# A change to a kernel

A Trainium2 kernel in Tile. Each change is traced through the code before it is run; then its result is given, and at the end why.

## The inputs

From the reference program:

~~~python
kernel_name = 'mk_decoder_preln_d2_seqx_r8_1fea44'
~~~

The reference program's inputs, by name, type and shape:

~~~text
x: float32 [4, 256, 256]
ctx_1024: float32 [4, 256, 128]
L0_attn_Wq: float32 [256, 256]
L0_attn_Wk: float32 [64, 256]
L0_attn_Wv: float32 [64, 256]
L0_attn_Wo: float32 [256, 256]
L0_xattn_in_proj_w: float32 [256, 128]
L0_xattn_conv_w: float32 [256, 1, 4]
L0_xattn_conv_b: float32 [256]
L0_xattn_x_proj_w: float32 [40, 256]
L0_xattn_dt_proj_w: float32 [256, 8]
L0_xattn_dt_proj_b: float32 [256]
L0_xattn_A_log: float32 [256, 16]
L0_xattn_D: float32 [256]
L0_ffn_gate_w: float32 [704, 256]
L0_ffn_up_w: float32 [704, 256]
L0_ffn_down_w: float32 [256, 704]
L0_ffn_gate_s: float32 [704]
L0_ffn_up_s: float32 [704]
L0_ffn_down_s: float32 [256]
L1_attn_w_qkv: float32 [3072, 256]
L1_attn_w_o: float32 [256, 2048]
L1_attn_qn_g: float32 [128]
L1_attn_qn_b: float32 [128]
L1_attn_kn_g: float32 [128]
L1_attn_kn_b: float32 [128]
L1_xattn_in_proj_w: float32 [256, 128]
L1_xattn_conv_w: float32 [256, 4]
L1_xattn_conv_b: float32 [256]
L1_xattn_x_proj_w: float32 [40, 256]
L1_xattn_dt_proj_w: float32 [256, 8]
L1_xattn_dt_proj_b: float32 [256]
L1_xattn_A_log: float32 [256, 16]
L1_xattn_D: float32 [256]
L1_ffn_Wr: float32 [32, 256]
L1_ffn_br: float32 [32]
L1_ffn_W1: float32 [32, 128, 256]
L1_ffn_W2: float32 [32, 256, 128]
L1_ffn_Ws1: float32 [256, 256]
L1_ffn_Ws2: float32 [256, 256]
~~~

## The kernel

This version passes the check below. Parts that the changes do not touch are left out, as marked.

~~~python
import itertools
import math
from contextlib import ExitStack, nullcontext
import concourse.bass as bass
import concourse.tile as tile
from concourse import mybir
from concourse.masks import make_identity
from concourse._compat import with_exitstack
F32 = mybir.dt.float32
I32 = mybir.dt.int32
AF = mybir.ActivationFunctionType
ALU = mybir.AluOpType
AX = mybir.AxisListType
P = 128
B, S, HID = 4, 256, 256
NT = B * S // P
TOK = B * S
M_CONVB, M_DTB, M_D, M_ALOG, M_COLS = 0, 2, 4, 6, 38
P_GATES, P_UPS, P_COLS = 2 * M_COLS, 2 * M_COLS + 6, 2 * M_COLS + 12
R_DOWNS, R_BR, R_QG, R_QB, R_KG, R_KB, R_CONV, R_COLS = 0, 256, 288, 416, 544, 672, 800, 2848
C_COS0, C_SIN0, C_MASK0, C_COS1, C_SIN1, C_MASK1, C_COLS = 0, 64, 128, 512, 768, 1024, 1408
INTER = 704
NIC = 6
NH1, NKV1, D1 = 16, 4, 128
NE, EM = 32, 128
NEG = -1.0e30
SOFTCAP = 30.0
E_LOW = math.exp(-SOFTCAP)
# ... lines 29 to 56 left out
):
    nc = tc.nc
    mm = nc.tensor.matmul
    cpool = ctx.enter_context(tc.tile_pool(name="cpool", bufs=1))
    small = ctx.enter_context(tc.tile_pool(name="small", bufs=4))
    work = ctx.enter_context(tc.tile_pool(name="work", bufs=2))
    def ps(pool):
        return pool.tile([P, 512], F32, tag="ps", name="ps")
    def psum_pools(stack, **bufs):
        return [
            stack.enter_context(tc.tile_pool(name=n, bufs=k, space=bass.MemoryType.PSUM))
            for n, k in bufs.items()
        ]
    x = cpool.tile([P, NT, HID], F32, name="x")
    x_tok = x_in.rearrange("(t p) d -> p t d", p=P)
    cst1 = cpool.tile([P, C_COLS - C_COS1], F32, name="cst1")
    row = cpool.tile([P, R_CONV - R_BR], F32, name="row")
    wqkv1 = cpool.tile([P, 2, 3072], F32, name="wqkv1")
    ident = cpool.tile([P, P], F32, name="ident")
    make_identity(nc, ident)
    nhalf = cpool.tile([P, 24], F32, name="nhalf")
    nc.gpsimd.memset(nhalf, -0.5)
    dpool = ctx.enter_context(tc.tile_pool(name="dpool", bufs=1, space=bass.MemoryType.DRAM))
    for b in range(B):
        nc.sync.dma_start(out=x[:, 2 * b : 2 * b + 2, :], in_=x_tok[:, 2 * b : 2 * b + 2, :])
    def rsqrt_steps(v, n):
        r_, t_ = [small.tile([P, n], F32, tag=f"rs_{k}{n}", name=f"rs_{k}", bufs=1) for k in "rt"]
        nc.vector.tensor_scalar(
            r_.bitcast(I32), v.bitcast(I32), -0.5, float(0x5F3759DF), ALU.mult, ALU.add
        )
        for _ in range(3):
            nc.vector.tensor_mul(t_, v, r_)
            nc.vector.scalar_tensor_tensor(t_, t_, -0.5, r_, ALU.mult, ALU.mult)
            nc.vector.scalar_tensor_tensor(r_, t_, 1.5, r_, ALU.add, ALU.mult)
        return r_
    def ln_stats(srcs):
        n = len(srcs)
        mv = small.tile([P, n, 2], F32, tag="ln_mv", name="ln_mv")
        for i, s in enumerate(srcs):
            st = small.tile([P, 6], F32, tag="ln_st", name="ln_st")
            nc.vector.bn_stats(st, s)
            nc.vector.bn_aggr(mv[:, i, :], st)
        rs = small.tile([P, n], F32, tag="ln_rs", name="ln_rs")
        nc.vector.tensor_scalar(rs, mv[:, :, 1], 1e-5, None, ALU.add)
        nc.gpsimd.tensor_tensor(rs, rs, nhalf[:, 0:n], ALU.pow)
        return mv, rs
    def ln_transposed(b, dst, pool):
        mv, rs = ln_stats([x[:, 2 * b + c, :] for c in range(2)])
        nb = small.tile([P, 2], F32, tag="l_nb", name="l_nb")
        nc.vector.scalar_tensor_tensor(nb, mv[:, :, 0], -1.0, rs, ALU.mult, ALU.mult)
        pt = ps(pool)
        for c in range(2):
            xn = work.tile([P, HID], F32, tag="xn", name="xn")
            nc.scalar.activation(
                xn, x[:, 2 * b + c, :], AF.Identity, bias=nb[:, c : c + 1], scale=rs[:, c : c + 1]
            )
            for f in range(2):
                nc.tensor.transpose(
                    pt[:, f * 256 + c * P : f * 256 + (c + 1) * P], xn[:, f * P : (f + 1) * P], ident
                )
        nc.scalar.copy(dst, pt.rearrange("p (f t) -> p f t", f=2))
    front = ctx.enter_context(tc.tile_pool(name="front", bufs=1))
    scan = ctx.enter_context(tc.tile_pool(name="scan", bufs=3))
    y_of = {}
    def tmp(name):
        return front.tile([P, 512], F32, tag="tmp", name=name, bufs=4)
    def mamba_front(l, bp, pool):
        taps, xproj, dtproj = mw[l]
        o = l * M_COLS
        u = front.tile([P, 2, 512], F32, tag="u", name="u")
        dt = front.tile([P, 2, 512], F32, tag=f"dt{bp}", name="dt")
        du = front.tile([P, 2, 512], F32, tag=f"du{bp}", name="du")
        y = front.tile([P, 2, 512], F32, tag=f"y{bp}", name="y")
        xdbl = front.tile([40, 512], F32, tag="xdbl", name="xdbl")
        negA = front.tile([P, 32], F32, tag="negA", name="negA", bufs=2)
        bc = dpool.tile([32, 512], F32, name=f"bc{l}{bp}")
        for c in range(2):
            pi = ps(pool)
            for k in range(4):
                mm(
                    pi.rearrange("p (b t) -> p b t", b=2),
                    lhsT=taps[:, k, c * P : (c + 1) * P],
                    rhs=ctxT[:, 2 * bp : 2 * bp + 2, k : k + S],
                    start=(k == 0),
                    stop=(k == 3),
                )
            nc.scalar.activation(
                u[:, c, :],
                pi,
                AF.Silu,
                bias=par[:, o + M_CONVB + c : o + M_CONVB + c + 1],
            )
        px = ps(pool)
        for c in range(2):
            mm(px[0:40, :], lhsT=xproj[:, c, :], rhs=u[:, c, :], start=(c == 0), stop=(c == 1))
        nc.scalar.copy(xdbl, px[0:40, :])
        nc.sync.dma_start(out=bc, in_=xdbl[8:40, :])
        nc.scalar.activation(negA, par[:, o + M_ALOG : o + M_ALOG + 32], AF.Exp)
        nc.vector.tensor_scalar(negA, negA, 1e-25, -1.0, ALU.max, ALU.mult)
        for c in range(2):
            bias = par[:, o + M_DTB + c : o + M_DTB + c + 1]
            pd = ps(pool)
            mm(pd, lhsT=dtproj[:, c * P : (c + 1) * P], rhs=xdbl[0:8, :], start=True, stop=True)
            z = dt[:, c, :]
            nc.scalar.activation(z, pd, AF.Softplus, bias=bias)
            nc.vector.tensor_mul(du[:, c, :], z, u[:, c, :])
            nc.gpsimd.memset(z.rearrange("p (s t) -> p s t", s=2)[:, :, 0:1], 1e28)
            nc.scalar.activation(
                y[:, c, :], u[:, c, :], AF.Copy, scale=par[:, o + M_D + c : o + M_D + c + 1]
            )
        y_of[l, bp] = y
        return dt, du, y, negA, bc
    def mamba_scan(parts, psd, psy=None):
        dt, du, y, negA, bc = parts
        def row_of(r, name):
            t_ = scan.tile([P, 512], F32, tag=name, name=name)
            nc.sync.dma_start(out=t_, in_=bc[r : r + 1, :].to_broadcast([P, 512]))
            return t_
        def state(n, c, bt, ct):
            a = c * 16 + n
            h = psd.tile([P, 512], F32, tag="ps", name="h")
            nc.scalar.activation(h, dt[:, c, :], AF.Exp, scale=negA[:, a : a + 1])
            db = scan.tile([P, 512], F32, tag="db", name="db")
            nc.gpsimd.tensor_mul(db, bt, du[:, c, :])
            nc.vector.tensor_tensor_scan(h, h, db, 0.0, ALU.mult, ALU.add)
            hc = scan.tile([P, 512], F32, tag="hc", name="hc")
            nc.vector.tensor_mul(hc, h, ct)
            return hc
        if psy is None:
            for n in range(16):
                bt, ct = row_of(n, "bt"), row_of(16 + n, "ct")
                for c in range(2):
                    nc.gpsimd.tensor_add(y[:, c, :], y[:, c, :], state(n, c, bt, ct))
                yield
            return
        for c in range(2):
            yp = ps(psy)
            for n in range(16):
                hc = state(n, c, row_of(n, "bt"), row_of(16 + n, "ct"))
                if n % 2 == 0:
                    mm(yp, lhsT=ident, rhs=hc, start=(n == 0), stop=(n == 14))
                else:
                    nc.gpsimd.tensor_add(y[:, c, :], y[:, c, :], hc)
                    yield
            nc.vector.tensor_add(y[:, c, :], y[:, c, :], yp)
    def run(gen, steps=99, later=0):
        tc.cur_priority += later
        for _ in range(steps):
            if next(gen, "end") == "end":
                break
        tc.cur_priority -= later
    def mamba_gate(l, b, pool):
        mv, rs = ln_stats([x[:, 2 * b + c, :] for c in range(2)])
        nb = small.tile([P, 2], F32, tag="g_nb", name="g_nb")
        nc.vector.scalar_tensor_tensor(nb, mv[:, :, 0], -1.0, rs, ALU.mult, ALU.mult)
        pt = ps(pool)
        for c in range(2):
            sz = work.tile([P, S], F32, tag="sz", name="sz")
            nc.scalar.activation(
                sz, x[:, 2 * b + c, :], AF.Silu, bias=nb[:, c : c + 1], scale=rs[:, c : c + 1]
            )
            yg = work.tile([P, S], F32, tag="yg", name="yg")
            nc.vector.tensor_mul(yg, y_of[l, b // 2][:, c, (b % 2) * S : (b % 2 + 1) * S], sz)
            for lh in range(2):
                nc.tensor.transpose(
                    pt[:, lh * 256 + c * P : lh * 256 + (c + 1) * P],
                    yg[:, lh * P : (lh + 1) * P],
                    ident,
                )
        xb = x[:, 2 * b : 2 * b + 2, :]
        nc.vector.tensor_add(xb, xb, pt.rearrange("p (t d) -> p t d", t=2))
    stage_a = ctx.enter_context(ExitStack())
    mp = stage_a.enter_context(tc.tile_pool(name="mp", bufs=1))
    par = mp.tile([P, P_COLS], F32, name="par")
    ctxT = mp.tile([P, B, S + 3], F32, name="ctxT")
# ... lines 232 to 234 left out
    mw = []
    for l, (i_, x_, d_) in enumerate(
        ((m0_inproj, m0_xproj, m0_dtproj), (m1_inproj, m1_xproj, m1_dtproj))
    ):
        inproj = mp.tile([P, 256], F32, name="inproj")
        taps = mp.tile([P, 4, 256], F32, name="taps")
        xproj = mp.tile([P, 2, 40], F32, name="xproj")
        dtproj = mp.tile([8, 256], F32, name="dtproj")
        nc.scalar.dma_start(out=inproj, in_=i_)
        src = rows[:, R_CONV + 1024 * l : R_CONV + 1024 * (l + 1)].to_broadcast([P, 1024])
        nc.scalar.dma_start(out=taps, in_=src.rearrange("p (k e) -> p k e", k=4))
        nc.scalar.dma_start(out=xproj, in_=x_)
        nc.scalar.dma_start(out=dtproj, in_=d_)
        (nc.vector if l == 0 else nc.gpsimd).tensor_mul(
            taps, taps, inproj.unsqueeze(1).to_broadcast([P, 4, 256])
        )
        mw.append((taps, xproj, dtproj))
    pa, pb, pc, psd, psy, pf = psum_pools(stage_a, pa=1, pb=2, pc=1, psd=2, psy=1, pf=1)
    with ExitStack() as ph:
        wp = ph.enter_context(tc.tile_pool(name="a0w", bufs=1))
        ap = ph.enter_context(tc.tile_pool(name="a0", bufs=2))
        cst = wp.tile([P, C_COS1], F32, name="cst0")
        nc.scalar.dma_start(out=cst, in_=consts[:, 0:C_COS1])
        wqkv0 = wp.tile([P, 2, 384], F32, name="wqkv0")
        nc.sync.dma_start(out=wqkv0, in_=wqkv0_in)
        wo0 = wp.tile([P, 2, HID], F32, name="wo0")
        nc.sync.dma_start(out=wo0, in_=wo0_in)
        e_low = wp.tile([P, P], F32, name="e_low")
        nc.gpsimd.memset(e_low, E_LOW)
        far = wp.tile([P, 384], F32, name="far")
        nc.vector.tensor_scalar(far, cst[:, C_MASK0 : C_MASK0 + 384], 1.0, 500.0, ALU.subtract, ALU.mult)
        def head0(b):
            xnT = work.tile([P, 2, S], F32, tag="xnT", name="xnT")
            ln_transposed(b, xnT, pa)
            r = ap.tile([P, 2, 12, 32], F32, tag="r", name="r")
            rr = ap.tile([P, 2, 10, 32], F32, tag="rr", name="rr")
            for c in range(2):
                pq = ps(pa)
                for f in range(2):
                    mm(
                        pq[:, 0:384],
                        lhsT=xnT[:, f, c * P : (c + 1) * P],
                        rhs=wqkv0[:, f, :],
                        start=(f == 0),
                        stop=(f == 1),
                    )
                cos = cst[:, C_COS0 + 32 * c : C_COS0 + 32 * c + 32]
                sin = cst[:, C_SIN0 + 32 * c : C_SIN0 + 32 * c + 32]
                q3 = pq[:, 0:320].rearrange("p (h d) -> p h d", d=32)
                nc.vector.tensor_mul(r[:, c, 0:10, :], q3, cos.unsqueeze(1).to_broadcast([P, 10, 32]))
                nc.vector.tensor_mul(
                    rr[:, c].rearrange("p h (two d) -> p h two d", two=2),
                    pq[:, 0:320].rearrange("p (h two d) -> p h two d", two=2, d=16)[:, :, ::-1, :],
                    sin.rearrange("p (two d) -> p two d", two=2).unsqueeze(1).to_broadcast([P, 10, 2, 16]),
                )
                nc.scalar.copy(
                    r[:, c, 10:12, :], pq[:, 320:384].rearrange("p (h d) -> p h d", d=32)
                )
            nc.vector.tensor_add(r[:, :, 0:10, :], r[:, :, 0:10, :], rr)
            rf = r.rearrange("p c h d -> p (c h) d")
            mean = small.tile([P, 24], F32, tag="a0_mean", name="a0_mean")
            nc.vector.tensor_reduce(mean, rf, AX.X, ALU.add)
            nc.vector.scalar_tensor_tensor(
                rf, mean.unsqueeze(2).to_broadcast([P, 24, 32]), -1.0 / 32, rf, ALU.mult, ALU.add
            )
            sq = ap.tile([P, 24, 32], F32, tag="sq", name="sq")
            nc.scalar.activation(sq, rf, AF.Square)
            rs = small.tile([P, 2, 12], F32, tag="a0_rs", name="a0_rs")
            rs24 = rs.rearrange("p c h -> p (c h)")
            nc.vector.tensor_reduce(rs24, sq, AX.X, ALU.add)
            nc.vector.tensor_scalar(rs24, rs24, 1.0 / 32, 1e-6, ALU.mult, ALU.add)
            rs = rsqrt_steps(rs24, 24).rearrange("p (c h) -> p c h", c=2)
            qn = ap.tile([P, 2, 8, 32], F32, tag="qn", name="qn")
            krep = ap.tile([P, 2, 2, 4, 32], F32, tag="krep", name="krep")
            vn = ap.tile([P, 2, 2, 33], F32, tag="vn", name="vn")
            nc.gpsimd.memset(vn[:, :, :, 32:33], 1.0)
            nc.vector.tensor_mul(
                qn, r[:, :, 0:8, :], rs[:, :, 0:8].unsqueeze(3).to_broadcast([P, 2, 8, 32])
            )
            nc.vector.tensor_mul(
                vn[:, :, :, 0:32], r[:, :, 10:12, :], rs[:, :, 10:12].unsqueeze(3).to_broadcast([P, 2, 2, 32])
            )
            for c in range(2):
                nc.vector.tensor_mul(
                    krep[:, c],
                    r[:, c, 8:10, :].unsqueeze(2).to_broadcast([P, 2, 4, 32]),
                    rs[:, c, 8:10].unsqueeze(2).unsqueeze(3).to_broadcast([P, 2, 4, 32]),
                )
            return qn, krep, vn
        def tail0(b, qn, krep, vn):
            qkT = ap.tile([P, 4, S], F32, tag="qkT", name="qkT")
# ... lines 326 to 341 left out
            at = ap.tile([P, 2, 8, 32], F32, tag="at", name="at")
            for g in range(2):
                pr = ap.tile([P, 4, 384], F32, tag="pr", name="pr")
                for j in range(4):
                    hp = slice(32 * j, 32 * j + 32)
                    psc = ps(pb)
                    mm(psc[:, 0:384], lhsT=ident, rhs=far, start=True, stop=False)
                    mm(psc[:, 0:256], lhsT=qkT[hp, 2 + g, 0:P], rhs=qkT[hp, g, :], start=False, stop=False)
                    mm(
                        psc[:, 256:384],
                        lhsT=qkT[hp, 2 + g, P:256],
                        rhs=qkT[hp, g, P:256],
                        start=False,
                        stop=True,
                    )
                    nc.scalar.activation(
                        pr[:, j, :], psc[:, 0:384], AF.Tanh, scale=256.0 / (math.sqrt(32.0) * SOFTCAP)
                    )
                nc.scalar.activation(pr, pr, AF.Exp, scale=SOFTCAP)
                po = ps(pc)
                po4 = po[:, 0:264].rearrange("p (c j d) -> p c j d", c=2, j=4)
                mm(
# ... lines 364 to 374 left out
                rden = small.tile([P, 2, 4], F32, tag="rden", name="rden")
# ... lines 376 to 381 left out
            attnT = ap.tile([P, 2, S], F32, tag="attnT", name="attnT")
# ... lines 383 to 404 left out
        s00 = mamba_scan(mamba_front(0, 0, pf), psd, psy)
        parts = [head0(0)]
        for b in range(B):
            if b + 1 < B:
                parts.append(head0(b + 1))
            if b == 2:
                run(s00)
            tail0(b, *parts[b])
            if b == 0:
                s01 = mamba_scan(mamba_front(0, 1, pf), psd, psy)
    nc.sync.dma_start(out=wqkv1, in_=wqkv1_in)
    nc.scalar.dma_start(out=cst1, in_=consts[:, C_COS1:C_COLS])
    nc.scalar.dma_start(out=row, in_=rows[:, R_BR:R_CONV].to_broadcast([P, R_CONV - R_BR]))
    wh = wqkv1[:, :, 0 : 20 * D1].rearrange("p f (h d) -> p f h d", d=D1)
    wmean = cpool.tile([P, 2, 20], F32, name="wmean")
    nc.vector.tensor_reduce(wmean, wh, AX.X, ALU.add)
# ... lines 421 to 423 left out
    with ExitStack() as ph:
        wp = ph.enter_context(tc.tile_pool(name="f0w", bufs=1))
        fp = ph.enter_context(tc.tile_pool(name="f0", bufs=2))
        downs = wp.tile([P, HID], F32, name="downs")
        nc.sync.dma_start(out=downs, in_=rows[:, R_DOWNS : R_DOWNS + HID].to_broadcast([P, HID]))
        gw = wp.tile([P, 2, INTER], F32, name="gw")
        nc.sync.dma_start(out=gw, in_=gate_in)
        uw = wp.tile([P, 2, INTER], F32, name="uw")
        nc.sync.dma_start(out=uw, in_=up_in)
        dw = wp.tile([P, NIC, HID], F32, name="dw")
        nc.sync.dma_start(out=dw, in_=down_in)
        nc.gpsimd.tensor_mul(dw, dw, downs.unsqueeze(1).to_broadcast([P, NIC, HID]))
        scans = []
        for hf in range(2):
            if hf == 1:
                run(s01)
            xnT = wp.tile([P, 2, 512], F32, tag="f_xnT", name="f_xnT")
# ... lines 441 to 443 left out
            hT = wp.tile([P, NIC, 512], F32, tag="hT", name="hT")
            for ic in range(NIC):
# ... lines 446 to 456 left out
                sg = fp.tile([P, 512], F32, tag="sg", name="sg")
# ... lines 458 to 484 left out
    with ExitStack() as ph:
        wp = ph.enter_context(tc.tile_pool(name="a1w", bufs=1))
        ap = ph.enter_context(tc.tile_pool(name="a1", bufs=2))
        ps_q, ps_s, ps_t, ps_o, psd = psum_pools(ph, ps_q=2, ps_s=1, ps_t=2, ps_o=1, psd1=2)
        scans = [mamba_scan(p, psd) for p in scans]
        wo1 = wp.tile([P, NH1, HID], F32, name="wo1")
        nc.sync.dma_start(out=wo1, in_=wo1_in)
        tabs = []
        for gcol, bcol in ((R_QG, R_QB), (R_KG, R_KB)):
            g_ = row[:, gcol - R_BR : gcol - R_BR + D1]
            b_ = row[:, bcol - R_BR : bcol - R_BR + D1]
            cg = wp.tile([P, 2, D1], F32, name=f"cg{gcol}")
            sg = wp.tile([P, 2, D1], F32, name=f"sg{gcol}")
            bt = wp.tile([P, 2, D1], F32, name=f"bt{gcol}")
            bs = wp.tile([P, 2, D1], F32, tag="bs", name="bs")
# ... lines 500 to 514 left out
        btT = wp.tile([P, S], F32, name="btT")
# ... lines 516 to 519 left out
        def rsqrt(ss, scale):
            v = small.tile([P, 2, 4], F32, tag="rq", name="rq")
            nc.vector.tensor_scalar(v, ss, 1.0 / D1 / scale**2, 1e-5 / scale**2, ALU.mult, ALU.add)
            nc.gpsimd.tensor_tensor(v, v, nhalf[:, 0:8].rearrange("p (c h) -> p c h", c=2), ALU.pow)
            return v
        def project(xnT, c, ch):
            pq = ps(ps_q)
            for f in range(2):
                mm(
                    pq,
                    lhsT=xnT[:, f, c * P : (c + 1) * P],
                    rhs=wqkv1[:, f, ch * 512 : (ch + 1) * 512],
                    start=(f == 0),
                    stop=(f == 1),
                )
            return pq
        def rotate(xnT, c, ch, ss):
            cg, sg, _ = tabs[ch == 4]
            pq = project(xnT, c, ch)
            for i in range(4):
                sq = ap.tile([P, D1], F32, tag="sq", name="sq", bufs=1)
# ... lines 541 to 543 left out
            qr = ap.tile([P, 4, D1], F32, tag="qr", name="qr", bufs=2)
            qs = ap.tile([P, 4, D1], F32, tag="qs", name="qs", bufs=1)
            nc.vector.tensor_mul(
                qr,
                pq.rearrange("p (h d) -> p h d", h=4),
                cg[:, c, :].unsqueeze(1).to_broadcast([P, 4, D1]),
            )
            nc.vector.tensor_mul(
                qs.rearrange("p h (two d) -> p h two d", two=2),
                pq.rearrange("p (h two d) -> p h two d", h=4, two=2)[:, :, ::-1, :],
                sg[:, c, :].rearrange("p (two d) -> p two d", two=2).unsqueeze(1).to_broadcast([P, 4, 2, 64]),
            )
            nc.vector.tensor_add(qr, qr, qs)
            return qr
        def transposed(qr, c, dst):
            pt = ps(ps_t)
            for i in range(4):
                nc.tensor.transpose(pt[:, i * P : (i + 1) * P], qr[:, i, :], ident)
            nc.scalar.copy(dst[:, :, c * P : (c + 1) * P], pt.rearrange("p (h t) -> p h t", h=4))
        def queries(xnT, g, qT):
            ss = small.tile([P, 2, 4], F32, tag="qss", name="qss")
            for c in range(2):
                transposed(rotate(xnT, c, g, ss[:, c, :]), c, qT)
            return rsqrt(ss, qks)
        def keys_values(b):
            xnT = work.tile([P, 2, S], F32, tag="xnT", name="xnT")
            ln_transposed(b, xnT, ps_t)
            kT = ap.tile([P, NKV1, S], F32, tag="kT", name="kT")
            ss = small.tile([P, 2, 4], F32, tag="qss", name="qss")
            krs = [rotate(xnT, c, 4, ss[:, c, :]) for c in range(2)]
            rk = rsqrt(ss, 1.0)
            for c in range(2):
                for i in range(4):
                    nc.vector.scalar_tensor_tensor(
                        krs[c][:, i, :], krs[c][:, i, :], rk[:, c, i : i + 1], tabs[1][2][:, c, :],
                        ALU.mult, ALU.add,
                    )
                transposed(krs[c], c, kT)
            return xnT, kT
        def offsets(kT):
            e = ap.tile([P, NKV1, 384], F32, tag="e", name="e", bufs=1)
            pe = ps(ps_s)
            mm(pe, lhsT=btT[:, 0:P], rhs=kT[:, :, 0:P], start=True, stop=True)
            nc.vector.tensor_add(
                e[:, :, 0:P],
                pe.rearrange("p (g k) -> p g k", g=4),
                mask1[:, 0:P].unsqueeze(1).to_broadcast([P, 4, P]),
            )
            for gp in range(2):
                pe = ps(ps_s)
                mm(pe, lhsT=btT[:, P:256], rhs=kT[:, 2 * gp : 2 * gp + 2, :], start=True, stop=True)
                nc.vector.tensor_add(
                    e[:, 2 * gp : 2 * gp + 2, P:384],
                    pe.rearrange("p (g k) -> p g k", g=2),
                    mask1[:, P:384].unsqueeze(1).to_broadcast([P, 2, 256]),
                )
            return e
        def values(xnT):
            vt = ap.tile([P, 2, NKV1 * D1], F32, tag="vt", name="vt", bufs=1)
            for c in range(2):
                nc.scalar.copy(vt[:, c, :], project(xnT, c, 5))
            return vt
        def scores(qT, rq, kT, e):
            sc = ap.tile([P, 4, 384], F32, tag="sc", name="sc")
            p0 = ps(ps_s)
            for j in range(4):
                mm(p0[:, j * P : (j + 1) * P], lhsT=qT[:, j, 0:P], rhs=kT[:, 0:P], start=True, stop=True)
            for j in range(4):
                nc.vector.scalar_tensor_tensor(
                    sc[:, j, 0:P], p0[:, j * P : (j + 1) * P], rq[:, 0, j : j + 1], e[:, 0:P],
                    ALU.mult, ALU.add,
                )
            for jp in range(2):
                p1 = ps(ps_s)
                for j in range(2):
                    mm(
                        p1[:, j * 256 : (j + 1) * 256],
                        lhsT=qT[:, 2 * jp + j, P:256],
                        rhs=kT,
                        start=True,
                        stop=True,
                    )
                for j in range(2):
                    h = 2 * jp + j
                    nc.vector.scalar_tensor_tensor(
                        sc[:, h, P:384], p1[:, j * 256 : (j + 1) * 256], rq[:, 1, h : h + 1], e[:, P:384],
                        ALU.mult, ALU.add,
                    )
            nm = small.tile([P, 2, 4], F32, tag="nm", name="nm")
            nc.vector.tensor_reduce(nm[:, 0, :], sc[:, :, 0:P], AX.X, ALU.max, negate=True)
            nc.vector.tensor_reduce(nm[:, 1, :], sc[:, :, P:384], AX.X, ALU.max, negate=True)
            rsum = small.tile([P, 2, 4], F32, tag="rsum", name="rsum")
            for j in range(4):
                for qc, part in ((0, sc[:, j, 0:P]), (1, sc[:, j, P:384])):
                    nc.scalar.activation(
                        part, part, AF.Exp, bias=nm[:, qc, j : j + 1], accum_out=rsum[:, qc, j : j + 1]
                    )
            pace.append(nc.vector.reciprocal(rsum, rsum).ins)
            for qc, part, w in ((0, sc[:, :, 0:P], P), (1, sc[:, :, P:384], 256)):
                nc.gpsimd.tensor_mul(part, part, rsum[:, qc, :].unsqueeze(2).to_broadcast([P, 4, w]))
            return sc
        def weighted(sc, vt, g, oT):
            vcols = slice(g * D1, (g + 1) * D1)
            pTb = ap.tile([P, 4, P], F32, tag="pTb", name="pTb", bufs=1)
# ... lines 648 to 651 left out
            for jp in range(2):
                pTa = ap.tile([P, 2, 2, P], F32, tag="pTa", name="pTa")
# ... lines 654 to 670 left out
                nc.scalar.copy(oT[:, 2 * jp : 2 * jp + 2, :], po.rearrange("p (j q) -> p j q", j=2))
        def project_out(b, gp, oTs):
            pout = ps(ps_o)
            for c in range(2):
# ... lines 675 to 684 left out
        gp = ph.enter_context(tc.tile_pool(name="gates", bufs=1))
        def route(xnT, pool):
            nt = NT // 2
            room = front.tile([P, 512], F32, tag="xdbl", name="room")
# ... lines 689 to 698 left out
            gate = gp.tile([P, nt, NE], F32, tag="gate", name="gate", bufs=2)
# ... lines 700 to 730 left out
            esel = gp.tile([P, nt, NE + 2], F32, tag="esel", name="esel")
# ... lines 732 to 742 left out
            em = gp.tile([P, nt, NE + 2], F32, tag="em", name="em")
# ... lines 744 to 749 left out
            gs = gp.tile([P, nt], F32, tag="gs", name="gs")
# ... lines 751 to 757 left out
        def moe(hf, ps_p, ps_h, acc):
            xnT = front.tile([P, 2, 512], F32, tag=f"dt{hf}", name="moe_xnT")
# ... lines 760 to 762 left out
            gt = dpool.tile([NE, 512], F32, name=f"gt{hf}")
            root = rsqrt_steps(gate.rearrange("p t e -> p (t e)"), 4 * NE)
            nc.vector.tensor_mul(root, root, gate.rearrange("p t e -> p (t e)"))
            pg = ps(ps_p)
            for t in range(4):
                mm(pg[0:NE, t * P : (t + 1) * P], lhsT=root[:, t * NE : (t + 1) * NE], rhs=ident, start=True, stop=True)
            gT = tmp("gT")[0:NE, :]
            nc.scalar.copy(gT, pg[0:NE, :])
            nc.sync.dma_start(out=gt, in_=gT)
            yield
            def weights(src1, src2):
                slots.append(slots.pop(0))
                w = front.tile([P, 2, 512], F32, tag=slots[-1], name="w")
                nc.sync.dma_start(out=w[:, :, 0:256].rearrange("p e (f m) -> p e f m", f=2), in_=src1)
                nc.sync.dma_start(out=w[:, :, 256:512], in_=src2)
                return w
            def rows(e):
                g = scan.tile([P, 512], F32, tag="gr", name="gr", bufs=2)
                nc.sync.dma_start(out=g, in_=gt[e : e + 1, :].to_broadcast([P, 512]))
                return g
            def hidden(w, g=None):
                ph_ = ps(ps_h)
                for f in range(2):
                    mm(ph_, lhsT=w[:, f * P : (f + 1) * P], rhs=xnT[:, f, :], start=(f == 0), stop=(f == 1))
                h = tmp("hT")
                if g is None:
                    nc.scalar.activation(h, ph_, AF.Relu)
                else:
                    nc.vector.scalar_tensor_tensor(h, ph_, 0.0, g, ALU.max, ALU.mult)
                nc.scalar.activation(h, h, AF.Square)
                return h
            po = [ps(p) for p in acc]
            def add_out(w, h, start=False, stop=False):
                for t in range(4):
                    mm(
                        po[t // 2][:, (t % 2) * 256 : (t % 2 + 1) * 256],
                        lhsT=h[:, t * P : (t + 1) * P],
                        rhs=w[:, 256:512],
                        start=start and t % 2 == 0,
                        stop=stop and t % 2 == 1,
                    )
# ... lines 804 to 806 left out
            for ep in range(NE // 2):
                w = weights(w1_in[:, 2 * ep : 2 * ep + 2], w2_in[:, 2 * ep : 2 * ep + 2])
                for i in range(2):
                    waiting.append((w[:, i, :], hidden(w[:, i, :], rows(2 * ep + i))))
                    add_out(*waiting.pop(0), start=(done == 0))
                    done += 1
                yield
            add_out(*waiting.pop(0))
            add_out(*waiting.pop(0), stop=True)
            for t2 in range(2):
                xb = x[:, 4 * hf + 2 * t2 : 4 * hf + 2 * t2 + 2, :]
# ... lines 818 to 821 left out
        def finish():
            b, g, sc, xnT = scored.pop(0)
            if g == 0:
                vts[:] = [values(xnT)]
            vt = vts[0]
            oTs.append(ap.tile([P, 4, S], F32, tag="oT", name="oT", bufs=2))
            weighted(sc, vt, g, oTs[-1])
            if g % 2 == 1:
                project_out(b, g // 2, oTs)
                oTs.clear()
        def score():
            b, g, qT, rq, kT, xnT = queued.pop(0)
            if g == 0:
                es[:] = [offsets(kT)]
            e = es[0]
            scored.append((b, g, scores(qT, rq, kT[:, g, :], e[:, g, :]), xnT))
        moes = [moe(0, ps_t, ps_t, [ps_q, ps_q]), moe(1, psd, psd, [ps_s, ps_o])]
        for b in range(B):
            xnT, kT = keys_values(b)
            for g in range(NKV1):
                qT = ap.tile([P, 4, S], F32, tag="qT", name="qT", bufs=2)
# ... lines 843 to 849 left out
                with tc.issue_after(pace[-3]) if len(pace) > 2 else nullcontext():
                    if step < 12:
                        run(scans[0], 16 * (step + 1) // 12 - 16 * step // 12)
                    else:
                        run(scans[1], 1)
                if step == 12:
                    for bb in range(2):
# ... lines 857 to 861 left out
        for _ in range(8):
            run(moes[0], 1)
            run(scans[1], 2)
        for bb in range(2, 4):
# ... lines 866 to 891 left out
def kernel(**inputs):
# ... lines 893 to 897 left out
    def chunks(w):
        k, n = w.shape
        return w.reshape(k // P, P, n).transpose(1, 0, 2)
    def percol(v):
        return chunks(v.reshape(v.shape[0], -1)).reshape(P, -1)
    def pad768(v):
        o = np.zeros((NIC * P,) + v.shape[1:], f32)
        o[: v.shape[0]] = v
        return o
    cols = []
    for l in range(2):
        p = f"L{l}_xattn_"
        cols += [
            percol(a[p + "conv_b"]),
            percol(a[p + "dt_proj_b"]),
            percol(a[p + "D"]),
            percol(a[p + "A_log"]),
        ]
    cols += [percol(pad768(a["L0_ffn_gate_s"])), percol(pad768(a["L0_ffn_up_s"]))]
    rows = [
        a["L0_ffn_down_s"],
        a["L1_ffn_br"],
        a["L1_attn_qn_g"],
        a["L1_attn_qn_b"],
        a["L1_attn_kn_g"],
        a["L1_attn_kn_b"],
    ]
    rows += [a[f"L{l}_xattn_conv_w"].reshape(256, 4).T.ravel() for l in range(2)]
# ... lines 926 to 954 left out
    args = [
        nc.dram_tensor(n, v.shape, mybir.dt.from_np(v.dtype), kind="ExternalInput").ap()
        for n, v in arrays.items()
    ]
    args.append(nc.dram_tensor("out_dram", (TOK, HID), F32, kind="ExternalOutput").ap())
# ... lines 960 to 964 left out
~~~

## The check

Each version is built for the chip and then run in the instruction-level simulator with its race detector on. The run must end, and the outputs must be finite and agree with the reference within bounds. A version can fail by a data race, a semaphore race, a deadlock, NaN or inf, wrong values, a read of memory that it has not written, or a refusal by the build. The simulator fills memory that was never written with NaN and refuses most reads of bytes that still belong to an earlier tile. Tile gives a tile its slot at its first write; tiles of one tag take their slots in the order in which the code first writes them, while other ready work may be reordered; a deadlock over slots is found when the kernel is built.

## Change 1, to the kernel above

~~~diff
--- before.py
+++ after.py
@@ -7,6 +7,7 @@
 from concourse.masks import make_identity
 from concourse._compat import with_exitstack
 F32 = mybir.dt.float32
+BF16 = mybir.dt.bfloat16
 I32 = mybir.dt.int32
 AF = mybir.ActivationFunctionType
 ALU = mybir.AluOpType
@@ -15,11 +16,12 @@
 B, S, HID = 4, 256, 256
 NT = B * S // P
 TOK = B * S
-M_CONVB, M_DTB, M_D, M_ALOG, M_COLS = 0, 2, 4, 6, 38
+M_CONVW, M_CONVB, M_DTB, M_D, M_ALOG, M_COLS = 0, 8, 10, 12, 14, 46
 P_GATES, P_UPS, P_COLS = 2 * M_COLS, 2 * M_COLS + 6, 2 * M_COLS + 12
-R_DOWNS, R_BR, R_QG, R_QB, R_KG, R_KB, R_CONV, R_COLS = 0, 256, 288, 416, 544, 672, 800, 2848
+R_DOWNS, R_BR, R_QG, R_QB, R_KG, R_KB, R_COLS = 0, 256, 288, 416, 544, 672, 800
 C_COS0, C_SIN0, C_MASK0, C_COS1, C_SIN1, C_MASK1, C_COLS = 0, 64, 128, 512, 768, 1024, 1408
 INTER = 704
+NEAR = 192
 NIC = 6
 NH1, NKV1, D1 = 16, 4, 128
 NE, EM = 32, 128
@@ -70,7 +72,7 @@
     x = cpool.tile([P, NT, HID], F32, name="x")
     x_tok = x_in.rearrange("(t p) d -> p t d", p=P)
     cst1 = cpool.tile([P, C_COLS - C_COS1], F32, name="cst1")
-    row = cpool.tile([P, R_CONV - R_BR], F32, name="row")
+    row = cpool.tile([P, R_COLS - R_BR], F32, name="row")
     wqkv1 = cpool.tile([P, 2, 3072], F32, name="wqkv1")
     ident = cpool.tile([P, P], F32, name="ident")
     make_identity(nc, ident)
@@ -80,14 +82,16 @@
     for b in range(B):
         nc.sync.dma_start(out=x[:, 2 * b : 2 * b + 2, :], in_=x_tok[:, 2 * b : 2 * b + 2, :])
     def rsqrt_steps(v, n):
-        r_, t_ = [small.tile([P, n], F32, tag=f"rs_{k}{n}", name=f"rs_{k}", bufs=1) for k in "rt"]
+        r_ = small.tile([P, n], F32, tag=f"rs_r{n}", name="rs_r")
+        t_ = small.tile([P, n], F32, tag=f"rs_t{n}", name="rs_t")
         nc.vector.tensor_scalar(
             r_.bitcast(I32), v.bitcast(I32), -0.5, float(0x5F3759DF), ALU.mult, ALU.add
         )
         for _ in range(3):
-            nc.vector.tensor_mul(t_, v, r_)
-            nc.vector.scalar_tensor_tensor(t_, t_, -0.5, r_, ALU.mult, ALU.mult)
-            nc.vector.scalar_tensor_tensor(r_, t_, 1.5, r_, ALU.add, ALU.mult)
+            nc.vector.tensor_mul(t_, r_, r_)
+            nc.vector.tensor_mul(t_, t_, v)
+            nc.vector.tensor_scalar(t_, t_, -0.5, 1.5, ALU.mult, ALU.add)
+            nc.vector.tensor_mul(r_, r_, t_)
         return r_
     def ln_stats(srcs):
         n = len(srcs)
@@ -97,13 +101,14 @@
             nc.vector.bn_stats(st, s)
             nc.vector.bn_aggr(mv[:, i, :], st)
         rs = small.tile([P, n], F32, tag="ln_rs", name="ln_rs")
-        nc.vector.tensor_scalar(rs, mv[:, :, 1], 1e-5, None, ALU.add)
+        nb = small.tile([P, n], F32, tag="ln_nb", name="ln_nb")
+        nc.gpsimd.tensor_scalar(nb, mv[:, :, 0], -1.0, None, ALU.mult)
+        nc.gpsimd.tensor_scalar(rs, mv[:, :, 1], 1e-5, None, ALU.add)
         nc.gpsimd.tensor_tensor(rs, rs, nhalf[:, 0:n], ALU.pow)
-        return mv, rs
+        nc.gpsimd.tensor_mul(nb, nb, rs)
+        return nb, rs
     def ln_transposed(b, dst, pool):
-        mv, rs = ln_stats([x[:, 2 * b + c, :] for c in range(2)])
-        nb = small.tile([P, 2], F32, tag="l_nb", name="l_nb")
-        nc.vector.scalar_tensor_tensor(nb, mv[:, :, 0], -1.0, rs, ALU.mult, ALU.mult)
+        nb, rs = ln_stats([x[:, 2 * b + c, :] for c in range(2)])
         pt = ps(pool)
         for c in range(2):
             xn = work.tile([P, HID], F32, tag="xn", name="xn")
@@ -117,9 +122,7 @@
         nc.scalar.copy(dst, pt.rearrange("p (f t) -> p f t", f=2))
     front = ctx.enter_context(tc.tile_pool(name="front", bufs=1))
     scan = ctx.enter_context(tc.tile_pool(name="scan", bufs=3))
-    y_of = {}
-    def tmp(name):
-        return front.tile([P, 512], F32, tag="tmp", name=name, bufs=4)
+    y_of, loads = {}, []
     def mamba_front(l, bp, pool):
         taps, xproj, dtproj = mw[l]
         o = l * M_COLS
@@ -141,10 +144,7 @@
                     stop=(k == 3),
                 )
             nc.scalar.activation(
-                u[:, c, :],
-                pi,
-                AF.Silu,
-                bias=par[:, o + M_CONVB + c : o + M_CONVB + c + 1],
+                u[:, c, :], pi, AF.Silu, bias=par[:, o + M_CONVB + c : o + M_CONVB + c + 1]
             )
         px = ps(pool)
         for c in range(2):
@@ -154,11 +154,12 @@
         nc.scalar.activation(negA, par[:, o + M_ALOG : o + M_ALOG + 32], AF.Exp)
         nc.vector.tensor_scalar(negA, negA, 1e-25, -1.0, ALU.max, ALU.mult)
         for c in range(2):
-            bias = par[:, o + M_DTB + c : o + M_DTB + c + 1]
             pd = ps(pool)
             mm(pd, lhsT=dtproj[:, c * P : (c + 1) * P], rhs=xdbl[0:8, :], start=True, stop=True)
             z = dt[:, c, :]
-            nc.scalar.activation(z, pd, AF.Softplus, bias=bias)
+            nc.scalar.activation(
+                z, pd, AF.Softplus, bias=par[:, o + M_DTB + c : o + M_DTB + c + 1]
+            )
             nc.vector.tensor_mul(du[:, c, :], z, u[:, c, :])
             nc.gpsimd.memset(z.rearrange("p (s t) -> p s t", s=2)[:, :, 0:1], 1e28)
             nc.scalar.activation(
@@ -170,7 +171,7 @@
         dt, du, y, negA, bc = parts
         def row_of(r, name):
             t_ = scan.tile([P, 512], F32, tag=name, name=name)
-            nc.sync.dma_start(out=t_, in_=bc[r : r + 1, :].to_broadcast([P, 512]))
+            loads.append(nc.sync.dma_start(out=t_, in_=bc[r : r + 1, :].to_broadcast([P, 512])).ins)
             return t_
         def state(n, c, bt, ct):
             a = c * 16 + n
@@ -199,16 +200,12 @@
                     nc.gpsimd.tensor_add(y[:, c, :], y[:, c, :], hc)
                     yield
             nc.vector.tensor_add(y[:, c, :], y[:, c, :], yp)
-    def run(gen, steps=99, later=0):
-        tc.cur_priority += later
+    def run(gen, steps=99):
         for _ in range(steps):
             if next(gen, "end") == "end":
                 break
-        tc.cur_priority -= later
     def mamba_gate(l, b, pool):
-        mv, rs = ln_stats([x[:, 2 * b + c, :] for c in range(2)])
-        nb = small.tile([P, 2], F32, tag="g_nb", name="g_nb")
-        nc.vector.scalar_tensor_tensor(nb, mv[:, :, 0], -1.0, rs, ALU.mult, ALU.mult)
+        nb, rs = ln_stats([x[:, 2 * b + c, :] for c in range(2)])
         pt = ps(pool)
         for c in range(2):
             sz = work.tile([P, S], F32, tag="sz", name="sz")
@@ -236,20 +233,34 @@
     for l, (i_, x_, d_) in enumerate(
         ((m0_inproj, m0_xproj, m0_dtproj), (m1_inproj, m1_xproj, m1_dtproj))
     ):
-        inproj = mp.tile([P, 256], F32, name="inproj")
-        taps = mp.tile([P, 4, 256], F32, name="taps")
-        xproj = mp.tile([P, 2, 40], F32, name="xproj")
-        dtproj = mp.tile([8, 256], F32, name="dtproj")
+        inproj = mp.tile([P, 256], F32, name=f"inproj{l}")
+        xproj = mp.tile([P, 2, 40], F32, name=f"xproj{l}")
+        dtproj = mp.tile([8, 256], F32, name=f"dtproj{l}")
         nc.scalar.dma_start(out=inproj, in_=i_)
-        src = rows[:, R_CONV + 1024 * l : R_CONV + 1024 * (l + 1)].to_broadcast([P, 1024])
-        nc.scalar.dma_start(out=taps, in_=src.rearrange("p (k e) -> p k e", k=4))
         nc.scalar.dma_start(out=xproj, in_=x_)
         nc.scalar.dma_start(out=dtproj, in_=d_)
-        (nc.vector if l == 0 else nc.gpsimd).tensor_mul(
-            taps, taps, inproj.unsqueeze(1).to_broadcast([P, 4, 256])
+        mw.append([inproj, xproj, dtproj])
+    ones = mp.tile([P, P], F32, name="ones")
+    nc.gpsimd.memset(ones, 1.0)
+    pa, pb, pc, psd, psy, pf = psum_pools(stage_a, pa=1, pb=2, pc=1, psd=2, psy=1, pf=1)
+    def conv_taps(l):
+        diag = mp.tile([P, 4, 2, P], F32, tag="diag", name="diag")
+        taps = mp.tile([P, 4, 256], F32, name=f"taps{l}")
+        w = par[:, l * M_COLS + M_CONVW : l * M_COLS + M_CONVW + 8].rearrange("p (c k) -> p k c", k=4)
+        nc.vector.tensor_mul(
+            diag,
+            ident.unsqueeze(1).unsqueeze(1).to_broadcast([P, 4, 2, P]),
+            w.unsqueeze(3).to_broadcast([P, 4, 2, P]),
         )
-        mw.append((taps, xproj, dtproj))
-    pa, pb, pc, psd, psy, pf = psum_pools(stage_a, pa=1, pb=2, pc=1, psd=2, psy=1, pf=1)
+        for k in range(0, 4, 2):
+            pw = ps(pf)
+            mm(pw, lhsT=ones, rhs=diag[:, k : k + 2].rearrange("p k c e -> p (k c e)"), start=True, stop=True)
+            nc.vector.tensor_mul(
+                taps[:, k : k + 2, :],
+                pw.rearrange("p (k e) -> p k e", k=2),
+                mw[l][0].unsqueeze(1).to_broadcast([P, 2, 256]),
+            )
+        mw[l][0] = taps
     with ExitStack() as ph:
         wp = ph.enter_context(tc.tile_pool(name="a0w", bufs=1))
         ap = ph.enter_context(tc.tile_pool(name="a0", bufs=2))
@@ -261,8 +272,16 @@
         nc.sync.dma_start(out=wo0, in_=wo0_in)
         e_low = wp.tile([P, P], F32, name="e_low")
         nc.gpsimd.memset(e_low, E_LOW)
-        far = wp.tile([P, 384], F32, name="far")
-        nc.vector.tensor_scalar(far, cst[:, C_MASK0 : C_MASK0 + 384], 1.0, 500.0, ALU.subtract, ALU.mult)
+        far = wp.tile([P, 320], BF16, name="far")
+        identb = wp.tile([P, P], BF16, name="identb")
+        nc.vector.tensor_copy(identb, ident)
+        for lo, hi, m in ((0, NEAR, 0), (NEAR, 320, 256)):
+            src = cst[:, C_MASK0 + m : C_MASK0 + m + hi - lo]
+            nc.vector.tensor_scalar(far[:, lo:hi], src, 1.0, 500.0, ALU.subtract, ALU.mult)
+        prs = []
+        for k in range(2):
+            prs.append(wp.tile([P, 4, 384], F32, name=f"pr{k}"))
+            nc.gpsimd.memset(prs[k][:, :, NEAR:256], E_LOW)
         def head0(b):
             xnT = work.tile([P, 2, S], F32, tag="xnT", name="xnT")
             ln_transposed(b, xnT, pa)
@@ -315,7 +334,7 @@
                 vn[:, :, :, 0:32], r[:, :, 10:12, :], rs[:, :, 10:12].unsqueeze(3).to_broadcast([P, 2, 2, 32])
             )
             for c in range(2):
-                nc.vector.tensor_mul(
+                nc.gpsimd.tensor_mul(
                     krep[:, c],
                     r[:, c, 8:10, :].unsqueeze(2).to_broadcast([P, 2, 4, 32]),
                     rs[:, c, 8:10].unsqueeze(2).unsqueeze(3).to_broadcast([P, 2, 4, 32]),
@@ -341,23 +360,30 @@
                 )
             at = ap.tile([P, 2, 8, 32], F32, tag="at", name="at")
             for g in range(2):
-                pr = ap.tile([P, 4, 384], F32, tag="pr", name="pr")
+                pr = prs[g]
                 for j in range(4):
                     hp = slice(32 * j, 32 * j + 32)
                     psc = ps(pb)
-                    mm(psc[:, 0:384], lhsT=ident, rhs=far, start=True, stop=False)
-                    mm(psc[:, 0:256], lhsT=qkT[hp, 2 + g, 0:P], rhs=qkT[hp, g, :], start=False, stop=False)
+                    for _ in range(2):
+                        mm(psc[:, 0:320], lhsT=identb, rhs=far, start=True, stop=True)
+                    mm(psc[:, 0:320], lhsT=identb, rhs=far, start=True, stop=False)
+                    mm(psc[:, 0:NEAR], lhsT=qkT[hp, 2 + g, 0:P], rhs=qkT[hp, g, 0:NEAR], start=False, stop=False)
                     mm(
-                        psc[:, 256:384],
+                        psc[:, NEAR:320],
                         lhsT=qkT[hp, 2 + g, P:256],
                         rhs=qkT[hp, g, P:256],
                         start=False,
                         stop=True,
                     )
-                    nc.scalar.activation(
-                        pr[:, j, :], psc[:, 0:384], AF.Tanh, scale=256.0 / (math.sqrt(32.0) * SOFTCAP)
-                    )
-                nc.scalar.activation(pr, pr, AF.Exp, scale=SOFTCAP)
+                    for lo, hi in ((0, NEAR), (256, 384)):
+                        nc.scalar.activation(
+                            pr[:, j, lo:hi],
+                            psc[:, lo and NEAR : (lo and NEAR) + hi - lo],
+                            AF.Tanh,
+                            scale=256.0 / (math.sqrt(32.0) * SOFTCAP),
+                        )
+                for lo, hi in ((0, NEAR), (256, 384)):
+                    nc.scalar.activation(pr[:, :, lo:hi], pr[:, :, lo:hi], AF.Exp, scale=SOFTCAP)
                 po = ps(pc)
                 po4 = po[:, 0:264].rearrange("p (c j d) -> p c j d", c=2, j=4)
                 mm(
@@ -402,19 +428,22 @@
                     )
             xb = x[:, 2 * b : 2 * b + 2, :]
             nc.vector.tensor_add(xb, xb, pout.rearrange("p (t d) -> p t d", t=2))
+        conv_taps(0)
         s00 = mamba_scan(mamba_front(0, 0, pf), psd, psy)
-        parts = [head0(0)]
+        parts = [head0(0), head0(1)]
         for b in range(B):
-            if b + 1 < B:
-                parts.append(head0(b + 1))
-            if b == 2:
-                run(s00)
+            run(s00, 4)
+            if b + 2 < B:
+                parts.append(head0(b + 2))
             tail0(b, *parts[b])
             if b == 0:
                 s01 = mamba_scan(mamba_front(0, 1, pf), psd, psy)
-    nc.sync.dma_start(out=wqkv1, in_=wqkv1_in)
+            run(s00, 2)
+            if b == 0:
+                with tc.issue_after(loads[-1]):
+                    nc.sync.dma_start(out=wqkv1, in_=wqkv1_in)
     nc.scalar.dma_start(out=cst1, in_=consts[:, C_COS1:C_COLS])
-    nc.scalar.dma_start(out=row, in_=rows[:, R_BR:R_CONV].to_broadcast([P, R_CONV - R_BR]))
+    nc.scalar.dma_start(out=row, in_=rows[:, R_BR:R_COLS].to_broadcast([P, R_COLS - R_BR]))
     wh = wqkv1[:, :, 0 : 20 * D1].rearrange("p f (h d) -> p f h d", d=D1)
     wmean = cpool.tile([P, 2, 20], F32, name="wmean")
     nc.vector.tensor_reduce(wmean, wh, AX.X, ALU.add)
@@ -433,6 +462,7 @@
         dw = wp.tile([P, NIC, HID], F32, name="dw")
         nc.sync.dma_start(out=dw, in_=down_in)
         nc.gpsimd.tensor_mul(dw, dw, downs.unsqueeze(1).to_broadcast([P, NIC, HID]))
+        conv_taps(1)
         scans = []
         for hf in range(2):
             if hf == 1:
@@ -496,7 +526,7 @@
             cg = wp.tile([P, 2, D1], F32, name=f"cg{gcol}")
             sg = wp.tile([P, 2, D1], F32, name=f"sg{gcol}")
             bt = wp.tile([P, 2, D1], F32, name=f"bt{gcol}")
-            bs = wp.tile([P, 2, D1], F32, tag="bs", name="bs")
+            bs = wp.tile([P, 2, D1], F32, name=f"bs{gcol}")
             cos = cst1[:, 0:256].rearrange("p (c d) -> p c d", c=2)
             sin = cst1[:, C_SIN1 - C_COS1 : C_SIN1 - C_COS1 + 256].rearrange("p (c d) -> p c d", c=2)
             nc.gpsimd.tensor_mul(cg, cos, g_.unsqueeze(1).to_broadcast([P, 2, D1]))
@@ -537,23 +567,20 @@
             cg, sg, _ = tabs[ch == 4]
             pq = project(xnT, c, ch)
             for i in range(4):
-                sq = ap.tile([P, D1], F32, tag="sq", name="sq", bufs=1)
+                sq = ap.tile([P, D1], F32, tag="sq", name="sq", bufs=2)
                 nc.scalar.activation(
                     sq, pq[:, i * D1 : (i + 1) * D1], AF.Square, accum_out=ss[:, i : i + 1]
                 )
             qr = ap.tile([P, 4, D1], F32, tag="qr", name="qr", bufs=2)
             qs = ap.tile([P, 4, D1], F32, tag="qs", name="qs", bufs=1)
-            nc.vector.tensor_mul(
-                qr,
-                pq.rearrange("p (h d) -> p h d", h=4),
-                cg[:, c, :].unsqueeze(1).to_broadcast([P, 4, D1]),
-            )
             nc.vector.tensor_mul(
                 qs.rearrange("p h (two d) -> p h two d", two=2),
                 pq.rearrange("p (h two d) -> p h two d", h=4, two=2)[:, :, ::-1, :],
                 sg[:, c, :].rearrange("p (two d) -> p two d", two=2).unsqueeze(1).to_broadcast([P, 4, 2, 64]),
             )
-            nc.vector.tensor_add(qr, qr, qs)
+            p4 = pq.rearrange("p (h d) -> p h d", h=4)
+            nc.vector.tensor_mul(p4, p4, cg[:, c, :].unsqueeze(1).to_broadcast([P, 4, D1]))
+            nc.vector.tensor_add(qr, p4, qs)
             return qr
         def transposed(qr, c, dst):
             pt = ps(ps_t)
@@ -761,12 +788,14 @@
                 ln_transposed(2 * hf + bb, xnT[:, :, bb * S : (bb + 1) * S], ps_p)
             gate = route(xnT, ps_p)
             gt = dpool.tile([NE, 512], F32, name=f"gt{hf}")
-            root = rsqrt_steps(gate.rearrange("p t e -> p (t e)"), 4 * NE)
+            gpos = gp.tile([P, 4 * NE], F32, tag="gpos", name="gpos")
+            nc.vector.tensor_scalar(gpos, gate.rearrange("p t e -> p (t e)"), 1e-30, None, ALU.max)
+            root = rsqrt_steps(gpos, 4 * NE)
             nc.vector.tensor_mul(root, root, gate.rearrange("p t e -> p (t e)"))
             pg = ps(ps_p)
             for t in range(4):
                 mm(pg[0:NE, t * P : (t + 1) * P], lhsT=root[:, t * NE : (t + 1) * NE], rhs=ident, start=True, stop=True)
-            gT = tmp("gT")[0:NE, :]
+            gT = gp.tile([P, 512], F32, tag="hT", name="gT", bufs=4)[0:NE, :]
             nc.scalar.copy(gT, pg[0:NE, :])
             nc.sync.dma_start(out=gt, in_=gT)
             yield
@@ -777,14 +806,14 @@
                 nc.sync.dma_start(out=w[:, :, 256:512], in_=src2)
                 return w
             def rows(e):
-                g = scan.tile([P, 512], F32, tag="gr", name="gr", bufs=2)
+                g = gp.tile([P, 512], F32, tag="gr", name="gr", bufs=2)
                 nc.sync.dma_start(out=g, in_=gt[e : e + 1, :].to_broadcast([P, 512]))
                 return g
             def hidden(w, g=None):
                 ph_ = ps(ps_h)
                 for f in range(2):
                     mm(ph_, lhsT=w[:, f * P : (f + 1) * P], rhs=xnT[:, f, :], start=(f == 0), stop=(f == 1))
-                h = tmp("hT")
+                h = gp.tile([P, 512], F32, tag="hT", name="hT", bufs=4)
                 if g is None:
                     nc.scalar.activation(h, ph_, AF.Relu)
                 else:
@@ -835,6 +864,7 @@
                 es[:] = [offsets(kT)]
             e = es[0]
             scored.append((b, g, scores(qT, rq, kT[:, g, :], e[:, g, :]), xnT))
+        LAST0 = 13
         moes = [moe(0, ps_t, ps_t, [ps_q, ps_q]), moe(1, psd, psd, [ps_s, ps_o])]
         for b in range(B):
             xnT, kT = keys_values(b)
@@ -848,20 +878,20 @@
                     finish()
                 step = 4 * b + g
                 with tc.issue_after(pace[-3]) if len(pace) > 2 else nullcontext():
-                    if step < 12:
-                        run(scans[0], 16 * (step + 1) // 12 - 16 * step // 12)
+                    if step < LAST0:
+                        run(scans[0], 16 * (step + 1) // LAST0 - 16 * step // LAST0)
                     else:
                         run(scans[1], 1)
-                if step == 12:
+                if step == LAST0:
                     for bb in range(2):
                         mamba_gate(1, bb, ps_t)
                     run(moes[0], 1)
         score()
         while scored:
             finish()
-        for _ in range(8):
+        for _ in range(14):
             run(moes[0], 1)
-            run(scans[1], 2)
+            run(scans[1], 1)
         for bb in range(2, 4):
             mamba_gate(1, bb, psd)
         run(moes[1], 1)
@@ -908,6 +938,7 @@
     for l in range(2):
         p = f"L{l}_xattn_"
         cols += [
+            percol(a[p + "conv_w"].reshape(256, 4)),
             percol(a[p + "conv_b"]),
             percol(a[p + "dt_proj_b"]),
             percol(a[p + "D"]),
@@ -922,7 +953,6 @@
         a["L1_attn_kn_g"],
         a["L1_attn_kn_b"],
     ]
-    rows += [a[f"L{l}_xattn_conv_w"].reshape(256, 4).T.ravel() for l in range(2)]
     arrays = {
         "x": a["x"].reshape(TOK, HID),
         "ctxT": a["ctx_1024"].reshape(TOK, P).T,
~~~

### Trace

1. Hunks in order.
- `M_CONVW` shifts the `par` columns (`M_COLS` 46); `R_CONV` goes; `NEAR = 192`.
- `rsqrt_steps`: new Newton form; tags `rs_r*`, `rs_t*` go from 1 to 4 slots.
- `ln_stats` computes `nb` on GpSimd (tag `ln_nb`).
- `tmp` is removed; `loads` records the sync-queue row loads; `run` loses `later`.
- `mp`: weights per layer, `ones`, `diag`, `taps{l}`; `conv_taps` uses PSUM pool `pf`.
- `far` becomes bf16 [P, 320] with `identb`; `pr0`, `pr1` replace tag `pr`.
- `krep` moves to GpSimd; `tail0` scores use `psc[:, 0:320]`.
- `head0` runs two batches ahead; `s00` is stepped 4+2; the `wqkv1` load moves.
- `bs` per table, `sq` 2 slots; `rotate` multiplies in place in `pq`.
- `gpos`, `hT`, `gr` live in `gp`; `LAST0 = 13`; 14 final trips; the host packs `conv_w` into `par`.

2. Taps. `percol` of a [256, 4] array gives column `c*4+k`, matching `"p (c k) -> p k c"`. `diag[p,k,c,e] = ident[p,e]*w[p,k,c]`, and `lhsT=ones` sums over p, giving `conv_w[c*128+e, k]` on every partition. Each `pw` is 2*2*128 = 512 columns, one bank, and the multiply by `mw[l][0]` has one PSUM input. `conv_taps(0)` precedes `mamba_front(0, 0, pf)`; `conv_taps(1)` precedes the `hf` loop. The values equal the old broadcast taps.

3. Can three `head0` calls share two slots? Program order is head 0, 1, 2, tail 0, head 3, tail 1. `qn`, `krep`, `vn` of head 2 need the slots of head 0, freed by `tail0(0)`. Does tail 0 need something head 2 holds while blocked? Head 2's `pa` tiles drain first: `pt` into `xnT`, `pq` into `r` and `rr`, whose slots head 0 released once its own `qn`, `krep`, `vn` were written. Blocked head 2 holds `r` and `rs_r24`; the printed tail tags are `qkT`, `at`, `attnT`, `rden` and PSUM. Head 3 takes the `r` slot of head 1 and the fourth `rs_r24` slot, so its `pq` drains before tail 1. No cycle forms.

4. Scores. `far[:, 0:192]` comes from mask columns 0:192 and `far[:, 192:320]` from 256:384. -1000 has seven significant bits and is exact in bf16. The three `start=True` matmuls each overwrite columns 0:320. The Trainium skill (PSUM — Partial Sum Buffer) states that a first matmul clears the bank's written-bits and sets those of its own columns, so the two score matmuls add onto `far` once. `lo and NEAR` gives 0:192 for `lo=0` and 192:320 for `lo=256`, both written. Output is fp32.

5. `pr[:, :, 192:256]` is written only by the `memset` with `E_LOW`; Tanh and Exp skip it, so it survives all four batches in the printed lines. It equals the old value `exp(30*tanh(-large))` if keys 0..127 are masked for queries 192..255, a distance of at least 65. The mask is in `_constants` and the readers of `pr` are in `tail0`, both left out.

6. GpSimd operands. `mv`, `nb`, `rs`, `nhalf`, `r`, `krep` all come from SBUF pools. Each chain in `ln_stats` reads the partitions it wrote, on tiles that Tile tracks. `nb = -mean*rs` is unchanged in value.

7. `s00` yields 8 times per `c`, 16 in all, and the 17th `next` emits the last `tensor_add`. Counts are 6 after b=0, 12 after b=1, 16 then 17 in b=2: it completes. `loads` is non-empty at b=0, and `wqkv1` is written before the `wmean` reduce in program order. The row load it follows does not depend on `wqkv1`.

8. `rotate`. The Square activations and the `qs` multiply read `pq` before `tensor_mul(p4, p4, ...)` in program order, so they see unscaled values through a tracked write-after-read. The write is fp32, and `tensor_add(qr, p4, qs)` has one PSUM input.

9. Newton form. The new order squares `r_` first. With `gpos >= 1e-30`, `r_` is about 1e15 and its square 1e30, finite; `root*gate` is 0 where the gate is 0. `rs24 >= 1e-6` is mild.

10. Late scans. Steps 0..12 telescope to `16*13//13 = 16`, so `scans[0]` is complete before `mamba_gate(1, bb, ps_t)` at step 13. `scans[1]` gets 3+14 = 17 calls for 16 yields. `moes[0]` has done 14 of 16 expert trips; its remainder and the `slots` list are left out. Tag `hT` keeps four slots, and the two closing `pop(0)` calls show two waiting plus one new, three live.

11. SBUF in bytes per partition, printed tiles, each padded to 32.
- Whole kernel: `cpool` 39296, `small` 1920+768+4096 = 6784, `work` 10240, `front` 30976, `scan` 24576; sum 111872.
- Layer-0 attention: `mp` 22112, `a0w` 20864, `a0` 43072; total 197920.
- FFN: 111872+22112+34816+4096 = 172896.
- Layer 1, `a1w`: 16384+6144+2048+1024 = 25600.
- `a1`: `sq` 1024, `qr` 4096, `qs` 2048, `kT` 8192, `e` 6144, `vt` 4096, `sc` 12288, `pTb` 2048, `pTa` 4096, `oT` 8192, `qT` 8192; sum 60416.
- `gates`: 1024+544+544+32+512+8192+4096 = 14944.
- Layer-1 total: 111872+25600+60416+14944 = 212832, with `mp` released, as the eight new PSUM banks require of `stage_a`.

The Trainium skill (SBUF — State Buffer) gives 224 KiB less 16 KiB of scratch, about 208 KiB = 212992. The printed tiles fit in about 208 KiB with next to nothing to spare, against 207264 before the change. Any further reserve by the builder is something the Trainium skill does not say.

12. Weighing. No printed line gives a certain fault. The nearest one is a refusal for space in layer 1, met at build time, where the byte sum stays barely within the limit of about 208 KiB. Next come the constant band of step 5, resting on the unseen mask, and the slot wait of step 3. The riskiest new access is head 2's first write of `qn`, closed by `tail0(b, *parts[b])` needing nothing that head 2 holds. The forecast is a pass, with thin margin on space.

Verdict before the run: it passes the check (chance of passing: 62 in 100).

### Result

The version passed the check.

## Why change 1 passed

A near version produced NaN or inf:

~~~text
NonfiniteError: rs_t_4845 has 13312 nonfinite elements, 81.25%
~~~

From that version to this one:

~~~diff
--- before.py
+++ after.py
@@ -789,5 +789,7 @@
             gate = route(xnT, ps_p)
             gt = dpool.tile([NE, 512], F32, name=f"gt{hf}")
-            root = rsqrt_steps(gate.rearrange("p t e -> p (t e)"), 4 * NE)
+            gpos = gp.tile([P, 4 * NE], F32, tag="gpos", name="gpos")
+            nc.vector.tensor_scalar(gpos, gate.rearrange("p t e -> p (t e)"), 1e-30, None, ALU.max)
+            root = rsqrt_steps(gpos, 4 * NE)
             nc.vector.tensor_mul(root, root, gate.rearrange("p t e -> p (t e)"))
             pg = ps(ps_p)
~~~

The weakest place was the new `rsqrt_steps` applied to the MoE gates. The rule is fp32 range in the code's own order of operations: `tensor_mul(t_, r_, r_)` squares the estimate before `v` is multiplied in.

For a gate of 0, the seed is close to the bit pattern `0x5F3759DF`, about 1.32e19. Trip 1 squares it to 1.75e38, still finite; times 0 gives 0, so `t_` becomes 1.5 and `r_` 1.98e19. Trip 2 squares that to 3.93e38, above the fp32 maximum of 3.40e38: inf, and inf times 0 is NaN.

The near version passed `gate` straight in. Its message fits: 13312 at 81.25% means 16384 elements, the [128, 128] `rs_t` of `moe`, not the 24-column one of `head0`. That is on average 26 of 32 entries per token, likely the unselected experts; `route` is left out.

`tensor_scalar(gpos, gate..., 1e-30, None, ALU.max)` closes it: `r_` stays near 1e15 and its square near 1e30. `tensor_mul(root, root, gate...)` uses the unclamped gate, so zero gates still give 0.

The original kernel also fed raw gates, but began each trip with `tensor_mul(t_, v, r_)`, which is 0, so `r_` was never squared and ended at 4.46e19. A chip run: not run.

The trace in hindsight. Step 9 decided it: it saw that the new order squares `r_` first and closed the risk with the `1e-30` floor, but it did not follow a zero gate to the overflow, and step 12 ranked space, the constant band and head 2's `qn` slot instead. The byte totals recount as given: 197920, 172896, 212832 and 207264 before. The pass settles that layer 1 fits, that three `head0` calls form no slot cycle, and that the `E_LOW` band agrees with the reference on these inputs. Steps 5 and 10 rested on left-out lines (mask, readers of `pr`, rest of `moe`); steps 3 and 11 counted printed tiles only.

To carry over. When a Newton reciprocal square root is reordered so that the estimate is squared before the input multiplies it, run an input of exactly 0 through every trip against the fp32 maximum at each call site, and check that a floor on the input precedes the call.
